# A change to a kernel

A Trainium2 kernel in raw Bass. Each change is traced through the code before it is run; then its result is given, and at the end why.

## The inputs

From the reference program:

~~~python
kernel_name = 'mk_vit_tower_d1_tok_img1024_r4_3a5fec'
~~~

The reference program's inputs, by name, type and shape:

~~~text
x: float32 [32, 3, 96, 96]
L0_tok_W_lin: float32 [256, 768]
L0_tok_b_lin: float32 [256]
L0_tok_class_token: float32 [1, 1, 256]
L0_tok_position_embeddings: float32 [1, 37, 256]
L0_attn_Wq: float32 [256, 256]
L0_attn_Wk: float32 [256, 256]
L0_attn_Wv: float32 [256, 256]
L0_attn_Wc: float32 [256, 256]
L0_ffn_w1: float32 [1024, 256]
L0_ffn_conv_w: float32 [1024, 1, 3]
L0_ffn_conv_b: float32 [1024]
L0_ffn_w2: float32 [256, 1024]
~~~

## The kernel

This version passes the check below. Parts that the changes do not touch are left out, as marked.

~~~python
import concourse.bass as bass
from concourse import mybir
from contextlib import ExitStack
def vit_tower(nc: bass.Bass, x, w_lin, b_lin, cls, pos, wq, wk, wv, wc, w1, conv_w, conv_b, w2, out):
    fp32 = mybir.dt.float32
    fp32r = mybir.dt.float32r
    bf16 = mybir.dt.bfloat16
    ALU = mybir.AluOpType
    ACT = mybir.ActivationFunctionType
    AX = mybir.AxisListType
    P = 128
    B, C, H, W = x.shape
    D, F = w_lin.shape
    HID = w1.shape[0]
    PS = 16
    HP, WP = H // PS, W // PS
    L = HP * WP + 1
    KF = F // P
    KD = D // P
    KH = HID // P
    HB = 16
    NHALF = B // HB
    GI = 8
    G = B // GI
    T = GI * L
    TI = P // L
    TILES = [(i * L, min(TI, GI - i) * L) for i in range(0, GI, TI)]
    NT = len(TILES)
    R = TI * L
    EPS_LN, EPS_K, EPS_Q = 1e-5, 1e-6, 1e-5
    ROUND = 1.5 * 2.0 ** 23
    QMAX = 127.0
    BANK = 512
    NPAIR = 4
    BY_POOL = (1, 3)
    def step_uses(g):
        f, e = g - 1, g - 2
        att, up, down, nxt = g < G, 0 <= f < G, e >= 0, g + 1 < G
        f2 = [("f2_01", e), ("f2_2", e)] * down
        use = [("v", g), ("q", g)] * att + [("w2T",)] * (g == 1) + [("xqT", f)] * up + [("scale", e)] * down
        use += [("emb01", g + 1)] * (nxt and g > 0) + [("emb2", g + 1)] * nxt
        use += [("x", 1, k) for k in range(KF)] * (g == 0)
        use += [("f1", f, i) for i in range(KH // 2 - 1)] * up + [("wc01", g), ("wc2", g)] * att
        use += [("w1T",)] * (g == 0) + [("f1", f, KH // 2 - 1)] * up + [("f2_01", e), ("f2_2", e)] * down
        use += [("hnT", g + 1), ("k", g + 1)] * nxt
        return use
    ring = [("lin", 0), ("lin", 1)] + [("x", 0, k) for k in range(KF)] + [("emb01", 0), ("emb2", 0), ("wsum",), ("emb01", 1)]
    ring += [("hnT", 0), ("k", 0)]
    ring += [u for g in range(G + 2) for u in step_uses(g)]
    pair_of = {key: n % NPAIR for n, key in enumerate(ring)}
    before = {key: ring[n - NPAIR] for n, key in enumerate(ring) if n >= NPAIR}
    with ExitStack() as ctx:
        def sb(name, shape, dt=fp32):
            return ctx.enter_context(nc.sbuf_tensor(name, shape, dt))
        def sem(name):
            return ctx.enter_context(nc.semaphore(name))
# ... lines 57 to 60 left out
        wq_sb, wk_sb, wv_sb, wc_sb = (sb(n, [P, KD, D]) for n in ("wq_sb", "wk_sb", "wv_sb", "wc_sb"))
# ... lines 62 to 64 left out
        w2T = sb("w2T", [P, KH, D], bf16)
# ... lines 66 to 76 left out
        wmean = sb("wmean", [P, 2])
# ... lines 78 to 82 left out
        o_sb = sb("o_sb", [R, 2, NT, D])
# ... lines 84 to 89 left out
        hnT = sb("hnT", [P, KD, T])
# ... lines 91 to 100 left out
        var2 = sb("var2", [R, NT])
        nmean2 = sb("nmean2", [R, NT])
        rstd2 = sb("rstd2", [R, NT])
# ... lines 104 to 110 left out
        xq = sb("xq", [R, NT, D])
        xq_hi = sb("xq_hi", [P, KD, T], fp32r)
        xq_lo = sb("xq_lo", [P, KD, T], fp32r)
        y = sb("y", [P, KH, T])
        act_h = sb("act_h", [P, KH, T])
        hmax = sb("hmax", [P, T])
        amax2 = sb("amax2", [R, NT])
        amc2 = sb("amc2", [R, NT])
        inv2 = sb("inv2", [R, NT])
        step2 = sb("step2", [R, NT])
        s_rep = sb("s_rep", [R, NT, P])
        s_row = sb("s_row", [P, T])
        z = sb("z", [P, KH, T])
        w1_sb = z[:, :, :].rearrange("p k t -> p (k t)")[:, :KH * D]
        w2_sb = y[:, :, :].rearrange("p k t -> p (k t)")[:, :KD * HID]
        q2 = sb("q2", [P, KH, T], bf16)
        pairs = [ctx.enter_context(nc.psum_tensor(f"pair{i}", [P, 2, BANK], fp32)) for i in range(NPAIR)]
        def pair(key):
            return pairs[pair_of[key]]
# ... lines 130 to 139 left out
        x_ps, emb_ps, hnT_ps, k_ps, v_ps, q_ps, wc_ps, xqT_ps, f1_ps, max_ps, row_ps, f2_ps = (sem(n) for n in (
            "x_ps", "emb_ps", "hnT_ps", "k_ps", "v_ps", "q_ps", "wc_ps", "xqT_ps", "f1_ps", "max_ps", "row_ps",
            "f2_ps"))
# ... lines 143 to 146 left out
        h2_ok, st2_ok, mv2_ok, var2_ok, rstd2_ok, cen_ok, cmax_ok, am1_ok, amc1_ok, inv1_ok, fac1_ok = (
            sem(n) for n in ("h2_ok", "st2_ok", "mv2_ok", "var2_ok", "rstd2_ok", "cen_ok", "cmax_ok", "am1_ok",
                             "amc1_ok", "inv1_ok", "fac1_ok"))
        qr_ok, xq_ok, hi_ok, lo_ok = (sem(n) for n in ("qr_ok", "xq_ok", "hi_ok", "lo_ok"))
        tap1_ok, tap0_ok, conv_ok, silu_ok, hmax_ok, am2_ok, amc2_ok, inv2_ok, step2_ok, rep_ok, row_ok = (
            sem(n) for n in ("tap1_ok", "tap0_ok", "conv_ok", "silu_ok", "hmax_ok", "am2_ok", "amc2_ok", "inv2_ok",
                             "step2_ok", "rep_ok", "row_ok"))
        z_ok, q2_ok, out_ok, mv_init = sem("z_ok"), sem("q2_ok"), sem("out_ok"), sem("mv_init")
        tap2_ok, tap2_added, zv_ok, regrouped, gate_ok = (sem(n) for n in (
            "tap2_ok", "tap2_added", "zv_ok", "regrouped", "gate_ok"))
        def emptied(key):
            what, n = key[0], (key[1] if len(key) > 1 else 0)
            return {
                "lin": (lin_ok, n + 1), "x": (xT_ok, n * KF + key[-1] + 1 if what == "x" else 0),
                "emb01": (h1_ok, n * NT + 2), "emb2": (h1_ok, n * NT + NT), "hnT": (hnT_ok, n + 1),
                "k": (k_ok, n + 1), "v": (kv_ok, n + 1), "q": (tq_ok, n + 1),
                "wc01": (h2_ok, n * NT + 2), "wc2": (h2_ok, n * NT + NT), "xqT": (lo_ok, n + 1),
                "wsum": (wmean_d, 1), "w1T": (w1T_ok, 1), "w2T": (w2T_ok, 1),
                "f1": (conv_ok, n * (KH // 2) + key[-1] + 1 if what == "f1" else 0), "scale": (row_ok, n + 1),
                "f2_01": (out_ok, n * NT + 2), "f2_2": (out_ok, n * NT + NT),
            }[what]
        def by_dve(f):
            return KH // 4 if f == G - 1 else 0
        x_v = x.rearrange("b c (hp p) w -> c b hp (p w)", p=PS)
        xT_v = xT[:, :, :].rearrange("p k (b l) -> p k b l", l=L)
        out_v = out.rearrange("b l d -> (b l) d")
        block = ctx.enter_context(nc.Block())
        @block.sync
# ... lines 175 to 203 left out
        def _(pool):
# ... lines 205 to 221 left out
            def inv_root(var, rstd, var_ok, rstd_ok, g):
                pool.wait_ge(var_ok, g + 1)
                nc.gpsimd.tensor_tensor(rstd[:, :], var[:, :], minus_half[:R, :], ALU.pow).then_inc(rstd_ok, 1)
            def regroup(half):
                for c in range(C):
                    pool.wait_ge(x_in[half][c], 16)
                    pool.wait_ge(x_ps, (half - 1) * KF + (c + 1) * KF // C)
                    nc.gpsimd.tensor_scalar(x_r[:, c, :, :].rearrange("r w (p q) -> r w p q", q=PS),
                                            x_sb[:, c, :].rearrange("r (p w q) -> r w p q", p=PS, q=PS), 1.0, 1.0,
                                            ALU.mult, ALU.mult).then_inc(regrouped, 1)
# ... lines 232 to 238 left out
            def centre(g):
                if g >= 1:
                    pool.wait_ge(qr_ok, g * NT)
                pool.wait_ge(var2_ok, g + 1)
                for j, (t0, n) in enumerate(TILES):
                    nc.gpsimd.tensor_scalar(cen[:n, j, :], h2[:n, g % 3, j, :], nmean2[:n, j:j + 1], 1.0, ALU.add,
                                            ALU.mult).then_inc(cen_ok, 1)
            def gate(g):
                pool.wait_ge(tq_ok, g + 1)
                nc.gpsimd.tensor_scalar(tq[:, :, :], tq[:, :, :], 1.0, 1.0, ALU.add, ALU.mult).then_inc(gate_ok, 1)
                pool.wait_ge(gate_ok, g + 1)
                pool.wait_ge(kvsum_ok, g + 1)
                if g >= 1:
                    pool.wait_ge(o_ok, g)
                nc.gpsimd.tensor_tensor(mix[:, :, :], kvsum[:, :, :], tq[:, :, :], ALU.mult).then_inc(mix_ok, 1)
            def round_tokens(g):
                if g >= 1:
                    pool.wait_ge(xqT_ps, g)
                pool.wait_ge(fac1_ok, g + 1)
                for j, (t0, n) in enumerate(TILES):
                    pool.wait_ge(qr_ok, g * NT + j + 1)
                    nc.gpsimd.tensor_scalar(xq[:n, j, :], qr[:n, j, :], -ROUND, step1[:n, j:j + 1], ALU.add,
                                            ALU.mult).then_inc(xq_ok, 1)
            def add_last_tap(f, i):
                pool.wait_ge(conv_ok, f * (KH // 2) + i + 1)
                yv, uv = (t[:, 2 * i:2 * i + 2, :].rearrange("p k (i l) -> p k i l", l=L)[:, :, :, :L - 1]
                          for t in (y, act_h))
                nc.gpsimd.tensor_tensor(yv, yv, uv, ALU.add).then_inc(tap2_added, 1)
            def scale_hidden(f):
                pool.wait_ge(row_ok, f + 1)
                for i in range(by_dve(f), KH // 2):
                    if f >= 1:
                        pool.wait_ge(q2_ok, KH // 2 * (f - 1) + i + 1)
                    nc.gpsimd.tensor_tensor(z[:, 2 * i:2 * i + 2, :], act_h[:, 2 * i:2 * i + 2, :],
                                            s_row[:, :].unsqueeze(1).to_broadcast([P, 2, T]),
                                            ALU.mult).then_inc(z_ok, 1)
            pool.wait_ge(small_ok, 1)
            inv_root(var1, rstd1, var1_ok, rstd1_ok, 0)
            normalise(0)
            pool.wait_ge(wscale_ok, 1)
            for n, (w_sb, w_in, r_d) in enumerate(((w1_sb, w1_in, w1r_d), (w2_sb, w2_in, w2r_d))):
                pool.wait_ge(w_in, 16)
                nc.gpsimd.tensor_scalar(w_sb[:, :], w_sb[:, :], wscale[:, n:n + 1], ROUND, ALU.mult,
                                        ALU.add).then_inc(r_d, 1)
                pool.wait_ge(r_d, 1)
                nc.gpsimd.tensor_scalar(w_sb[:, :], w_sb[:, :], -ROUND, 1.0, ALU.add, ALU.mult).then_inc(r_d, 1)
            regroup(1)
            for g in range(G + 2):
                f, e = g - 1, g - 2
                if 0 <= f < G:
                    round_tokens(f)
                if g < G:
                    gate(g)
                if e >= 0:
                    scale_hidden(e)
                if g + 1 < G:
                    inv_root(var1, rstd1, var1_ok, rstd1_ok, g + 1)
                    normalise(g + 1)
                if 0 <= f < G:
                    for i in BY_POOL:
                        add_last_tap(f, i)
                if g < G:
                    centre(g)
                    inv_root(var2, rstd2, var2_ok, rstd2_ok, g)
        @block.tensor
        def _(pe):
            def take(key):
                if key in before:
                    pe.wait_ge(*emptied(before[key]))
                return pair(key)
            def transpose_lin():
# ... lines 310 to 319 left out
            def transpose_x(half):
                for k in range(KF):
                    c, f0 = k // 2, (k % 2) * P
                    pe.wait_ge(regrouped if half else patches_ok, c + 1)
                    ps = take(("x", half, k))
                    n = HB * HP
# ... lines 326 to 329 left out
            def embed(g, j):
                t0, n = TILES[j]
                pe.wait_ge(xT_ok, KF * (g * GI // HB + 1))
                ps = take(("emb01" if j == 0 else "emb2", g)) if j != 1 else pair(("emb01", g))
                for k in range(KF):
                    last = nc.tensor.matmul(ps[:n, j % 2, :D], xT[:, k, g * T + t0:g * T + t0 + n], linT[:, k, :],
                                            start=(k == 0), stop=(k == KF - 1))
                last.then_inc(emb_ps, 1)
            def to_channels(g, key, src, src_ok, signal):
                ps = take((key, g))
                for j, (t0, n) in enumerate(TILES):
                    pe.wait_ge(src_ok, g * NT + j + 1)
                    for d in range(KD):
                        last = nc.tensor.transpose(ps[:, d, t0:t0 + n], src[:n, j, d * P:(d + 1) * P], ident[:n, :n])
                last.then_inc(signal, 1)
            def project(g, key, w_sb, signal):
                ps = take((key, g))
                pe.wait_ge(hnT_ok, g + 1)
                for e in range(KD):
                    for d in range(KD):
                        last = nc.tensor.matmul(ps[:, e, :T], w_sb[:, d, e * P:(e + 1) * P], hnT[:, d, :],
                                                start=(d == 0), stop=(d == KD - 1))
                last.then_inc(signal, 1)
            def attn_out(g):
                pe.wait_ge(o_ok, g + 1)
                for j, (t0, n) in enumerate(TILES):
                    if j != 1:
                        ps = take(("wc01" if j == 0 else "wc2", g))
                    for d in range(KD):
                        last = nc.tensor.matmul(ps[:n, j % 2, :D], o_t[:, d, t0:t0 + n], wc_sb[:, d, :],
                                                start=(d == 0), stop=(d == KD - 1))
                    last.then_inc(wc_ps, 1)
            def ffn_up(f, i):
                if i == 0:
                    pe.wait_ge(lo_ok, f + 1)
                    pe.wait_ge(w1T_ok, 1)
                ps = take(("f1", f, i))
                for b in range(2):
                    n = 0
                    for part in (xq_hi, xq_lo):
                        for d in range(KD):
                            last = nc.tensor.matmul(ps[:, b, :T], w1T[:, d, 2 * i + b, :], part[:, d, :],
                                                    start=(n == 0), stop=(n == 2 * KD - 1))
                            n += 1
                last.then_inc(f1_ps, 1)
            def ffn_max(f):
                pe.wait_ge(hmax_ok, f + 1)
                ps = take(("scale", f))
                for j, (t0, n) in enumerate(TILES):
                    last = nc.tensor.transpose(ps[:n, 0, j * P:(j + 1) * P], hmax[:, t0:t0 + n], ident[:, :])
                last.then_inc(max_ps, 1)
            def ffn_row(f):
                pe.wait_ge(rep_ok, f + 1)
                ps = pair(("scale", f))
                for j, (t0, n) in enumerate(TILES):
                    last = nc.tensor.transpose(ps[:, 1, t0:t0 + n], s_rep[:n, j, :], ident[:n, :n])
                last.then_inc(row_ps, 1)
            def ffn_down(f):
                pe.wait_ge(w2T_ok, 1)
                banks = [take(("f2_01", f))[:, 0], pair(("f2_01", f))[:, 1], take(("f2_2", f))[:, 0]]
                for k in range(KH):
                    pe.wait_ge(q2_ok, KH // 2 * f + k // 2 + 1)
                    for ps, (t0, n) in zip(banks, TILES):
                        last = nc.tensor.matmul(ps[:n, :D], q2[:, k, t0:t0 + n], w2T[:, k, :],
                                                start=(k == 0), stop=(k == KH - 1))
                        if k == KH - 1:
                            last.then_inc(f2_ps, 1)
            def weight_sum():
                pe.wait_ge(wabs_ok, 2)
                pe.wait_ge(ones_ok, 1)
                ps = take(("wsum",))
                nc.tensor.matmul(ps[:, 0, 0:2], ones[:, :], wabs[:, :], start=True, stop=True).then_inc(wsum_ps, 1)
            def transpose_up_weights():
                pe.wait_ge(identb_ok, 1)
# ... lines 404 to 424 left out
            weight_sum()
            embed(1, 0)
            embed(1, 1)
            pe.wait_ge(attn_w_in, 48)
            to_channels(0, "hnT", hn, hn_ok, hnT_ps)
            project(0, "k", wk_sb, k_ps)
            for g in range(G + 2):
                f, e = g - 1, g - 2
                if g < G:
                    project(g, "v", wv_sb, v_ps)
                    project(g, "q", wq_sb, q_ps)
                if g == 1:
                    transpose_down_weights()
                if 0 <= f < G:
                    to_channels(f, "xqT", xq, xq_ok, xqT_ps)
                if e >= 0:
                    ffn_max(e)
                if g == G:
                    ffn_up(f, 0)
                if 0 < g < G - 1:
                    embed(g + 1, 0)
                    embed(g + 1, 1)
                if e >= 0:
                    ffn_row(e)
                if g + 1 < G:
                    embed(g + 1, 2)
                if g == 0:
                    transpose_x(1)
                if 0 <= f < G:
                    for i in range(g == G, KH // 2 - 1):
                        ffn_up(f, i)
                if g == 0:
                    pe.wait_ge(wc_in, 16)
                if g < G:
                    attn_out(g)
                if g == 0:
                    transpose_up_weights()
                if 0 <= f < G:
                    ffn_up(f, KH // 2 - 1)
                if e >= 0:
                    ffn_down(e)
                if g + 1 < G:
                    to_channels(g + 1, "hnT", hn, hn_ok, hnT_ps)
                    project(g + 1, "k", wk_sb, k_ps)
        @block.scalar
        def _(act):
            act.wait_ge(xT_zero, 1)
            for n in range(2):
                k0, k1 = 4 * n, min(4 * n + 4, KF)
                act.wait_ge(lin_ps, n + 1)
                nb = (k1 - k0) // 2
                nc.scalar.copy(linT[:, k0:k1, :].rearrange("p (b k) d -> p b (k d)", b=nb),
                               pair(("lin", n))[:, :nb, :]).then_inc(lin_ok, 1)
            def collect_x(half):
                for k in range(KF):
                    act.wait_ge(x_ps, half * KF + k + 1)
                    n = HB * HP
                    for b in range(2):
# ... lines 483 to 486 left out
                    last.then_inc(xT_ok, 1)
            def evacuate(key, ps_ready, count, dst, done):
                act.wait_ge(ps_ready, count)
                nc.scalar.copy(dst, pair(key)[:, :, :T]).then_inc(done, 1)
            def keys_exp(g):
                act.wait_ge(k_ps, g + 1)
                if g >= 1:
                    act.wait_ge(ksum_ok, g)
                nc.scalar.activation(k_sb[:, :, :], pair(("k", g))[:, :, :T], ACT.Exp).then_inc(k_ok, 1)
            def query_tanh(g):
                act.wait_ge(q_ps, g + 1)
                if g >= 1:
                    act.wait_ge(o_ok, g)
                nc.scalar.activation(tq[:, :, :], pair(("q", g))[:, :, :T], ACT.Tanh, scale=0.5).then_inc(tq_ok, 1)
            def scale_tokens(g):
                act.wait_ge(fac1_ok, g + 1)
                if g >= 1:
                    act.wait_ge(xq_ok, g * NT)
                for j, (t0, n) in enumerate(TILES):
                    nc.scalar.activation(qr[:n, j, :], cen[:n, j, :], ACT.Identity, bias=round_sb[:n, :],
                                         scale=fac1[:n, j:j + 1]).then_inc(qr_ok, 1)
            def conv_middle(f, i):
                act.wait_ge(f1_ps, f * (KH // 2) + i + 1)
                if f >= 1:
                    act.wait_ge(silu_ok, (f - 1) * (KH // 2) + i + 1)
                for b in range(2):
                    k = 2 * i + b
                    nc.scalar.activation(y[:, k, :], pair(("f1", f, i))[:, b, :T], ACT.Identity, bias=cb_sb[:, k:k + 1],
                                         scale=cw_sb[:, k, 1:2]).then_inc(tap1_ok, 1)
                if i in BY_POOL:
                    if f >= 1:
                        act.wait_ge(z_ok, (f - 1) * (KH // 2) + i + 1)
                        act.wait_ge(hmax_ok, f)
                    for b in range(2):
                        k = 2 * i + b
                        src = pair(("f1", f, i))[:, b, :T].rearrange("p (i l) -> p i l", l=L)[:, :, 1:]
                        dst = act_h[:, k, :].rearrange("p (i l) -> p i l", l=L)[:, :, :L - 1]
                        nc.scalar.activation(dst, src, ACT.Copy, scale=cw_sb[:, k, 2:3]).then_inc(tap2_ok, 1)
            def silu(f, i):
                act.wait_ge(conv_ok, f * (KH // 2) + i + 1)
                if i in BY_POOL:
                    act.wait_ge(tap2_added, f * len(BY_POOL) + BY_POOL.index(i) + 1)
                if f >= 1:
                    act.wait_ge(z_ok, (f - 1) * (KH // 2) + i + 1)
                    act.wait_ge(hmax_ok, f)
                nc.scalar.activation(act_h[:, 2 * i:2 * i + 2, :], y[:, 2 * i:2 * i + 2, :],
                                     ACT.Silu).then_inc(silu_ok, 1)
            def scale_row(f):
                act.wait_ge(inv2_ok, f + 1)
                nc.scalar.copy(s_rep[:, :, :], inv2[:, :].unsqueeze(2).to_broadcast([R, NT, P])).then_inc(rep_ok, 1)
                act.wait_ge(row_ps, f + 1)
                if f >= 1:
                    act.wait_ge(z_ok, f * (KH // 2))
                nc.scalar.copy(s_row[:, :], pair(("scale", f))[:, 1, :T]).then_inc(row_ok, 1)
            def weight_sums():
                for n, (w_sb, w_in, magnitudes) in enumerate(((w1_sb, w1_in, act_h), (w2_sb, w2_in, q2))):
                    act.wait_ge(w_in, 16)
                    nc.scalar.activation(magnitudes[:, :, :].rearrange("p k t -> p (k t)")[:, :KH * D], w_sb[:, :], ACT.Abs, accum_out=wabs[:, n:n + 1]).then_inc(wabs_ok, 1)
            def collect_hi(g):
                act.wait_ge(xqT_ps, g + 1)
                if g >= 1:
                    act.wait_ge(f1_ps, g * (KH // 2))
                nc.scalar.copy(xq_hi[:, :, :], pair(("xqT", g))[:, :, :T]).then_inc(hi_ok, 1)
            collect_x(0)
            weight_sums()
            act.wait_ge(conv_in, 32)
            def keys(g):
                if g >= 1:
                    act.wait_ge(q_ps, g)
                evacuate(("hnT", g), hnT_ps, g + 1, hnT[:, :, :], hnT_ok)
                keys_exp(g)
            keys(0)
            for g in range(G + 2):
                f, e = g - 1, g - 2
                if 0 <= f < G:
                    scale_tokens(f)
                if g < G:
                    query_tanh(g)
                if g == 0:
                    collect_x(1)
                    act.wait_ge(w1T_ps, 1)
                    nc.scalar.copy(w1T[:, :, :, :].rearrange("p d k c -> p d (k c)"),
                                   pair(("w1T",))[:, :, :].bitcast(bf16)).then_inc(w1T_ok, 1)
                if g == 1:
                    act.wait_ge(w2T_ps, 1)
                    nc.scalar.copy(w2T[:, :, :].rearrange("p (a b) d -> p a (b d)", a=2),
                                   pair(("w2T",))[:, :, :].bitcast(bf16)).then_inc(w2T_ok, 1)
                if 0 <= f < G:
                    collect_hi(f)
                if e >= 0 and g != G:
                    scale_row(e)
                if 0 <= f < G:
                    for i in range(KH // 2):
                        conv_middle(f, i)
                        if g == G and i == 0:
                            scale_row(e)
                        if f == G - 1 and i >= 1:
                            silu(f, i - 1)
                if g + 1 < G:
                    keys(g + 1)
                if 0 <= f < G:
                    for i in range(KH // 2 if f < G - 1 else 0):
                        silu(f, i)
                    if f == G - 1:
                        silu(f, KH // 2 - 1)
        @block.vector
        def _(dve):
            def regroup(half):
                for c in range(C):
                    dve.wait_ge(x_in[half][c], 16)
                    nc.vector.tensor_copy(x_r[:, c, :, :].rearrange("r w (p q) -> r w p q", q=PS),
                                          x_sb[:, c, :].rearrange("r (p w q) -> r w p q", p=PS, q=PS)).then_inc(
                                              patches_ok, 1)
            def embed_add(g, j):
                    t0, n = TILES[j]
                    if g >= 2:
                        dve.wait_ge(h2_ok, (g - 1) * NT)
                    dve.wait_ge(emb_ps, g * NT + j + 1)
                    ps = pair(("emb01" if j < 2 else "emb2", g))
                    nc.vector.tensor_tensor(h1[:n, g % 2, j, :], ps[:n, j % 2, :D], pos_sb[:n, :], ALU.add).then_inc(h1_ok, 1)
            def moments(g, src, src_ok, st, mvv, nmean, var, st_ok, mv_ok, var_ok):
# ... lines 608 to 614 left out
                nc.vector.tensor_scalar(nmean[:, :], mvv[:, :, 0], -1.0, None, ALU.mult)
                nc.vector.tensor_scalar(var[:, :], mvv[:, :, 1], EPS_LN, None, ALU.add).then_inc(var_ok, 1)
            def key_values(g):
                dve.wait_ge(v_ps, g + 1)
                dve.wait_ge(k_ok, g + 1)
                nc.vector.tensor_tensor(kv_sb[:, :, :], pair(("v", g))[:, :, :T], k_sb[:, :, :], ALU.mult).then_inc(kv_ok, 1)
                first = k_sb[:, :, :].rearrange("p d (i l) -> p d i l", l=L)[:, :, :, 0]
                dve.wait_ge(kv_ok, g + 1)
                nc.vector.tensor_scalar(first, first, EPS_K, None, ALU.add).then_inc(keps_ok, 1)
            def running_sums(g):
                dve.wait_ge(start_ok, 1)
                dve.wait_ge(keps_ok, g + 1)
                nc.vector.tensor_tensor_scan(ksum[:, :, :].rearrange("p d t -> p (d t)"), image_start[:, :],
                                             k_sb[:, :, :].rearrange("p d t -> p (d t)"), 0.0, ALU.mult,
                                             ALU.add).then_inc(ksum_ok, 1)
                nc.vector.tensor_tensor_scan(kvsum[:, :, :].rearrange("p d t -> p (d t)"), image_start[:, :],
                                             kv_sb[:, :, :].rearrange("p d t -> p (d t)"), 0.0, ALU.mult,
                                             ALU.add).then_inc(kvsum_ok, 1)
# ... lines 633 to 645 left out
            def residual(g):
                if g >= 3:
                    dve.wait_ge(out_ok, (g - 2) * NT)
                for j, (t0, n) in enumerate(TILES):
                    dve.wait_ge(wc_ps, g * NT + j + 1)
                    ps = pair(("wc01" if j < 2 else "wc2", g))
                    nc.vector.scalar_tensor_tensor(h2[:n, g % 3, j, :], ps[:n, j % 2, :D], 0.5, h1[:n, g % 2, j, :], ALU.mult,
                                                   ALU.add).then_inc(h2_ok, 1)
            def token_scales(g):
                for j, (t0, n) in enumerate(TILES):
                    dve.wait_ge(cen_ok, g * NT + j + 1)
                    nc.vector.tensor_reduce(cmax[:n, j:j + 1], cen[:n, j, :], AX.X, ALU.max,
                                            apply_absolute_value=True).then_inc(cmax_ok, 1)
                dve.wait_ge(rstd2_ok, g + 1)
                dve.wait_ge(cmax_ok, g * NT + NT)
                if g >= 1:
                    dve.wait_ge(xq_ok, g * NT)
                nc.vector.tensor_tensor(amax1[:, :], cmax[:, :], rstd2[:, :], ALU.mult).then_inc(am1_ok, 1)
                dve.wait_ge(am1_ok, g + 1)
                nc.vector.tensor_scalar(step1[:, :], amax1[:, :], EPS_Q, 1.0 / QMAX, ALU.max, ALU.mult).then_inc(amc1_ok, 1)
                dve.wait_ge(amc1_ok, g + 1)
                nc.vector.reciprocal(inv1[:, :], step1[:, :]).then_inc(inv1_ok, 1)
                dve.wait_ge(inv1_ok, g + 1)
                nc.vector.tensor_tensor(fac1[:, :], inv1[:, :], rstd2[:, :], ALU.mult)
                nc.vector.tensor_scalar(step1[:, :], step1[:, :], wmean[:R, 0:1], None, ALU.mult).then_inc(fac1_ok, 1)
            def collect_lo(g):
                dve.wait_ge(hi_ok, g + 1)
                nc.vector.tensor_tensor(xq_lo[:, :, :], pair(("xqT", g))[:, :, :T], xq_hi[:, :, :].bitcast(fp32),
                                        ALU.subtract).then_inc(lo_ok, 1)
            def conv_sides(f, i):
                ps = pair(("f1", f, i))
                yv = y[:, :, :].rearrange("p k (i l) -> p k i l", l=L)
                if i in BY_POOL:
                    dve.wait_ge(tap2_ok, 2 * (f * len(BY_POOL) + BY_POOL.index(i) + 1))
                for b in range(2):
                    k, v = 2 * i + b, ps[:, b, :T].rearrange("p (i l) -> p i l", l=L)
                    dve.wait_ge(tap1_ok, f * KH + k + 1)
                    last = nc.vector.scalar_tensor_tensor(yv[:, k, :, 1:], v[:, :, :L - 1], cw_sb[:, k, 0:1],
                                                          yv[:, k, :, 1:], ALU.mult, ALU.add)
                    if i not in BY_POOL:
                        last.then_inc(tap0_ok, 1)
                if i not in BY_POOL:
                    done = f * (KH - 2 * len(BY_POOL)) + 2 * sum(m not in BY_POOL for m in range(i))
                    for b in range(2):
                        k, v = 2 * i + b, ps[:, b, :T].rearrange("p (i l) -> p i l", l=L)
                        dve.wait_ge(tap0_ok, done + b + 1)
                        last = nc.vector.scalar_tensor_tensor(yv[:, k, :, :L - 1], v[:, :, 1:], cw_sb[:, k, 2:3],
                                                              yv[:, k, :, :L - 1], ALU.mult, ALU.add)
                last.then_inc(conv_ok, 1)
            def hidden_max(f):
                dve.wait_ge(silu_ok, (f + 1) * (KH // 2))
                if f >= 1:
                    dve.wait_ge(max_ps, f)
                nc.vector.tensor_reduce(hmax[:, :], act_h[:, :, :].rearrange("p k t -> p t k"), AX.X, ALU.max,
                                        apply_absolute_value=True).then_inc(hmax_ok, 1)
            def hidden_scales(f):
                dve.wait_ge(max_ps, f + 1)
                ps = pair(("scale", f))
                for j, (t0, n) in enumerate(TILES):
                    last = nc.vector.tensor_reduce(amax2[:n, j:j + 1], ps[:n, 0, j * P:(j + 1) * P], AX.X, ALU.max)
                last.then_inc(am2_ok, 1)
                dve.wait_ge(am2_ok, f + 1)
                nc.vector.tensor_scalar(amc2[:, :], amax2[:, :], EPS_Q, 1.0 / QMAX, ALU.max, ALU.mult).then_inc(amc2_ok, 1)
                dve.wait_ge(amc2_ok, f + 1)
                nc.vector.reciprocal(inv2[:, :], amc2[:, :]).then_inc(inv2_ok, 1)
                nc.vector.tensor_scalar(step2[:, :], amc2[:, :], wmean[:R, 1:2], None, ALU.mult).then_inc(step2_ok, 1)
            def quantise_hidden(f):
                for i in range(by_dve(f)):
                    dve.wait_ge(row_ok, f + 1)
                    nc.vector.tensor_tensor(z[:, 2 * i:2 * i + 2, :], act_h[:, 2 * i:2 * i + 2, :],
                                            s_row[:, :].unsqueeze(1).to_broadcast([P, 2, T]),
                                            ALU.mult).then_inc(zv_ok, 1)
                for i in range(KH // 2):
                    if i < by_dve(f):
                        dve.wait_ge(zv_ok, i + 1)
                    else:
                        dve.wait_ge(z_ok, f * (KH // 2) + i + 1 - by_dve(f))
# ... lines 723 to 726 left out
            def finish(f):
                dve.wait_ge(step2_ok, f + 1)
                for j, (t0, n) in enumerate(TILES):
                    dve.wait_ge(f2_ps, f * NT + j + 1)
                    if f >= 2:
                        dve.wait_ge(stored[f % 2], 16 * NT * (f // 2))
                    ps = pair(("f2_01" if j < 2 else "f2_2", f))
                    nc.vector.scalar_tensor_tensor(o_sb[:n, f % 2, j, :], ps[:n, j % 2, :D], step2[:n, j:j + 1],
                                                   h2[:n, f % 3, j, :], ALU.mult, ALU.add).then_inc(out_ok, 1)
            regroup(0)
            for t in (mv, mv2, cmax, amax2):
                last = nc.vector.memset(t[:, :, :] if len(t.shape) == 3 else t[:, :], 1.0)
            last.then_inc(mv_init, 1)
            dve.wait_ge(mv_init, 1)
            def first_moments(g):
                moments(g, h1, h1_ok, stats, mv, nmean1, var1, st1_ok, mv1_ok, var1_ok)
            def second_moments(g):
                moments(g, h2, h2_ok, stats2, mv2, nmean2, var2, st2_ok, mv2_ok, var2_ok)
            def clip_weights(w_sb, wqq, r_d, ok):
                dve.wait_ge(r_d, 2)
                nc.vector.tensor_scalar(wqq[:, :, :].rearrange("p a b -> p (a b)"), w_sb[:, :], 1.0, -1.0, ALU.min,
                                        ALU.max).then_inc(ok, 1)
            dve.wait_ge(pos_ok, 1)
            for j in range(NT):
# ... lines 751 to 753 left out
            nc.vector.tensor_scalar(wmean[:, :], pair(("wsum",))[:, 0, 0:2], 1.0 / (HID * D), 1e-5, ALU.mult,
                                    ALU.max).then_inc(wmean_d, 1)
            dve.wait_ge(wmean_d, 1)
            nc.vector.reciprocal(wscale[:, :], wmean[:, :]).then_inc(wscale_ok, 1)
            embed_add(1, 0)
            embed_add(1, 1)
            for g in range(G + 2):
                f, e = g - 1, g - 2
                if 0 <= f < G:
                    token_scales(f)
                if g < G:
                    key_values(g)
                    running_sums(g)
                if e >= 0:
                    hidden_max(e)
                if 0 <= f < G:
                    collect_lo(f)
                if e >= 0:
                    hidden_scales(e)
                if g < G:
                    running_mean(g)
                if g + 1 < G:
                    first_moments(g + 1)
                if g == 0:
                    clip_weights(w1_sb, w1q, w1r_d, w1q_ok)
                if 0 <= f < G:
                    conv_sides(f, 0)
                    conv_sides(f, 1)
                if e >= 0:
                    quantise_hidden(e)
                if 0 <= f < G:
                    conv_sides(f, 2)
                if g < G:
                    residual(g)
                if 0 <= f < G:
                    conv_sides(f, 3)
                if g < G:
                    second_moments(g)
                if e >= 0:
                    finish(e)
                if g == 0:
                    clip_weights(w2_sb, w2q, w2r_d, w2q_ok)
_INS = ['x', 'L0_tok_W_lin', 'L0_tok_b_lin', 'L0_tok_class_token', 'L0_tok_position_embeddings', 'L0_attn_Wq',
        'L0_attn_Wk', 'L0_attn_Wv', 'L0_attn_Wc', 'L0_ffn_w1', 'L0_ffn_conv_w', 'L0_ffn_conv_b', 'L0_ffn_w2']
_OUTS = [((32, 37, 256), 'float32')]
def kernel(**inputs):
    import numpy as _np
    import concourse.bacc as _bacc
    from concourse import mybir as _mybir
# ... lines 803 to 805 left out
    for name in _INS:
        a = _np.ascontiguousarray(inputs[name])
        arrays[f"in_{name}_dram"] = a
        args.append(nc.dram_tensor(f"in_{name}_dram", a.shape, _mybir.dt.from_np(a.dtype), kind="ExternalInput").ap())
    for i, (shape, dtype) in enumerate(_OUTS):
        dt = _mybir.dt.from_np(_np.dtype(dtype))
        args.append(nc.dram_tensor(f"out_{i}_dram", shape, dt, kind="ExternalOutput").ap())
# ... lines 813 to 817 left out
~~~

## The check

Each version is built for the chip and then run in the instruction-level simulator with its race detector on. The run must end, and the outputs must be finite and agree with the reference within bounds. A version can fail by a data race, a semaphore race, a deadlock, NaN or inf, wrong values, a read of memory that it has not written, or a refusal by the build. The simulator fills memory that was never written with NaN and refuses most reads of bytes that still belong to an earlier tile. The race detector takes semaphore waits and drains, with what follows from them, as order. Queue order serves between TensorE's matmuls and transposes, except in the row-tile case below; on another engine it does not order a compute instruction's write after an earlier compute instruction's read, whatever the distance. It also counts as data races, when nothing orders them, two engines on one PSUM bank and 32-partition quadrant, reads included; two matmuls from different row tiles of one tiling mode into one bank and quadrant; and two Pool instructions in which different Q7 cores both read or both write the same 16 partitions, the cores being counted from each operand's start partition. A wait on an engine's compute instruction covers its earlier compute instructions. Most reads of SBUF or PSUM bytes last written under another tensor's name are refused, padding included.

## Change 1, to the kernel above

~~~diff
--- before.py
+++ after.py
@@ -35,18 +35,18 @@
     BY_POOL = (1, 3)
     def step_uses(g):
         f, e = g - 1, g - 2
-        att, up, down, nxt = g < G, 0 <= f < G, e >= 0, g + 1 < G
-        f2 = [("f2_01", e), ("f2_2", e)] * down
-        use = [("v", g), ("q", g)] * att + [("w2T",)] * (g == 1) + [("xqT", f)] * up + [("scale", e)] * down
+        up, down, nxt = f >= 0, e >= 0, g + 1 < G
+        use = [("v", g), ("q", g)] + [("w2T",)] * (g == 1) + [("xqT", f)] * up + [("scale", e)] * down
         use += [("emb01", g + 1)] * (nxt and g > 0) + [("emb2", g + 1)] * nxt
         use += [("x", 1, k) for k in range(KF)] * (g == 0)
-        use += [("f1", f, i) for i in range(KH // 2 - 1)] * up + [("wc01", g), ("wc2", g)] * att
+        use += [("f1", f, i) for i in range(KH // 2 - 1)] * up + [("wc01", g), ("wc2", g)]
         use += [("w1T",)] * (g == 0) + [("f1", f, KH // 2 - 1)] * up + [("f2_01", e), ("f2_2", e)] * down
-        use += [("hnT", g + 1), ("k", g + 1)] * nxt
-        return use
-    ring = [("lin", 0), ("lin", 1)] + [("x", 0, k) for k in range(KF)] + [("emb01", 0), ("emb2", 0), ("wsum",), ("emb01", 1)]
-    ring += [("hnT", 0), ("k", 0)]
-    ring += [u for g in range(G + 2) for u in step_uses(g)]
+        return use + [("hnT", g + 1), ("k", g + 1)] * nxt
+    ring = [("lin", 0), ("lin", 1)] + [("x", 0, k) for k in range(KF)]
+    ring += [("emb01", 0), ("emb2", 0), ("wsum",), ("emb01", 1), ("hnT", 0), ("k", 0)]
+    ring += [u for g in range(G) for u in step_uses(g)]
+    ring += [("xqT", G - 1), ("f1", G - 1, 0), ("f1", G - 1, 1), ("scale", G - 2), ("f1", G - 1, 2), ("f1", G - 1, 3)]
+    ring += [("scale", G - 1), ("f2_01", G - 2), ("f2_2", G - 2), ("f2_01", G - 1), ("f2_2", G - 1)]
     pair_of = {key: n % NPAIR for n, key in enumerate(ring)}
     before = {key: ring[n - NPAIR] for n, key in enumerate(ring) if n >= NPAIR}
     with ExitStack() as ctx:
@@ -114,6 +114,7 @@
         y = sb("y", [P, KH, T])
         act_h = sb("act_h", [P, KH, T])
         hmax = sb("hmax", [P, T])
+        hmax_a = hnT[:, 0, :]
         amax2 = sb("amax2", [R, NT])
         amc2 = sb("amc2", [R, NT])
         inv2 = sb("inv2", [R, NT])
@@ -152,8 +153,8 @@
             sem(n) for n in ("tap1_ok", "tap0_ok", "conv_ok", "silu_ok", "hmax_ok", "am2_ok", "amc2_ok", "inv2_ok",
                              "step2_ok", "rep_ok", "row_ok"))
         z_ok, q2_ok, out_ok, mv_init = sem("z_ok"), sem("q2_ok"), sem("out_ok"), sem("mv_init")
-        tap2_ok, tap2_added, zv_ok, regrouped, gate_ok = (sem(n) for n in (
-            "tap2_ok", "tap2_added", "zv_ok", "regrouped", "gate_ok"))
+        tap2_ok, tap2_added, zv_ok, regrouped, gate_ok, hmaxh_ok = (sem(n) for n in (
+            "tap2_ok", "tap2_added", "zv_ok", "regrouped", "gate_ok", "hmaxh_ok"))
         def emptied(key):
             what, n = key[0], (key[1] if len(key) > 1 else 0)
             return {
@@ -165,6 +166,8 @@
                 "f1": (conv_ok, n * (KH // 2) + key[-1] + 1 if what == "f1" else 0), "scale": (row_ok, n + 1),
                 "f2_01": (out_ok, n * NT + 2), "f2_2": (out_ok, n * NT + NT),
             }[what]
+        def by_pool(f, i):
+            return i in BY_POOL and f < G - 1
         def by_dve(f):
             return KH // 4 if f == G - 1 else 0
         x_v = x.rearrange("b c (hp p) w -> c b hp (p w)", p=PS)
@@ -283,23 +286,29 @@
                 pool.wait_ge(r_d, 1)
                 nc.gpsimd.tensor_scalar(w_sb[:, :], w_sb[:, :], -ROUND, 1.0, ALU.add, ALU.mult).then_inc(r_d, 1)
             regroup(1)
-            for g in range(G + 2):
+            for g in range(G):
                 f, e = g - 1, g - 2
-                if 0 <= f < G:
+                if f >= 0:
                     round_tokens(f)
-                if g < G:
-                    gate(g)
+                gate(g)
                 if e >= 0:
                     scale_hidden(e)
                 if g + 1 < G:
                     inv_root(var1, rstd1, var1_ok, rstd1_ok, g + 1)
                     normalise(g + 1)
-                if 0 <= f < G:
-                    for i in BY_POOL:
-                        add_last_tap(f, i)
-                if g < G:
+                if g < G - 1:
+                    if f >= 0:
+                        for i in BY_POOL:
+                            add_last_tap(f, i)
                     centre(g)
                     inv_root(var2, rstd2, var2_ok, rstd2_ok, g)
+            add_last_tap(G - 2, BY_POOL[0])
+            centre(G - 1)
+            inv_root(var2, rstd2, var2_ok, rstd2_ok, G - 1)
+            add_last_tap(G - 2, BY_POOL[1])
+            round_tokens(G - 1)
+            scale_hidden(G - 2)
+            scale_hidden(G - 1)
         @block.tensor
         def _(pe):
             def take(key):
@@ -428,19 +437,16 @@
             pe.wait_ge(attn_w_in, 48)
             to_channels(0, "hnT", hn, hn_ok, hnT_ps)
             project(0, "k", wk_sb, k_ps)
-            for g in range(G + 2):
+            for g in range(G):
                 f, e = g - 1, g - 2
-                if g < G:
-                    project(g, "v", wv_sb, v_ps)
-                    project(g, "q", wq_sb, q_ps)
+                project(g, "v", wv_sb, v_ps)
+                project(g, "q", wq_sb, q_ps)
                 if g == 1:
                     transpose_down_weights()
-                if 0 <= f < G:
+                if f >= 0:
                     to_channels(f, "xqT", xq, xq_ok, xqT_ps)
                 if e >= 0:
                     ffn_max(e)
-                if g == G:
-                    ffn_up(f, 0)
                 if 0 < g < G - 1:
                     embed(g + 1, 0)
                     embed(g + 1, 1)
@@ -450,22 +456,32 @@
                     embed(g + 1, 2)
                 if g == 0:
                     transpose_x(1)
-                if 0 <= f < G:
-                    for i in range(g == G, KH // 2 - 1):
+                if f >= 0:
+                    for i in range(KH // 2 - 1):
                         ffn_up(f, i)
                 if g == 0:
                     pe.wait_ge(wc_in, 16)
-                if g < G:
-                    attn_out(g)
+                attn_out(g)
                 if g == 0:
                     transpose_up_weights()
-                if 0 <= f < G:
+                if f >= 0:
                     ffn_up(f, KH // 2 - 1)
                 if e >= 0:
                     ffn_down(e)
                 if g + 1 < G:
                     to_channels(g + 1, "hnT", hn, hn_ok, hnT_ps)
                     project(g + 1, "k", wk_sb, k_ps)
+            to_channels(G - 1, "xqT", xq, xq_ok, xqT_ps)
+            ffn_up(G - 1, 0)
+            ffn_up(G - 1, 1)
+            ffn_max(G - 2)
+            ffn_up(G - 1, 2)
+            ffn_row(G - 2)
+            ffn_up(G - 1, 3)
+            ffn_max(G - 1)
+            ffn_down(G - 2)
+            ffn_row(G - 1)
+            ffn_down(G - 1)
         @block.scalar
         def _(act):
             act.wait_ge(xT_zero, 1)
@@ -513,7 +529,7 @@
                     k = 2 * i + b
                     nc.scalar.activation(y[:, k, :], pair(("f1", f, i))[:, b, :T], ACT.Identity, bias=cb_sb[:, k:k + 1],
                                          scale=cw_sb[:, k, 1:2]).then_inc(tap1_ok, 1)
-                if i in BY_POOL:
+                if by_pool(f, i):
                     if f >= 1:
                         act.wait_ge(z_ok, (f - 1) * (KH // 2) + i + 1)
                         act.wait_ge(hmax_ok, f)
@@ -524,7 +540,7 @@
                         nc.scalar.activation(dst, src, ACT.Copy, scale=cw_sb[:, k, 2:3]).then_inc(tap2_ok, 1)
             def silu(f, i):
                 act.wait_ge(conv_ok, f * (KH // 2) + i + 1)
-                if i in BY_POOL:
+                if by_pool(f, i):
                     act.wait_ge(tap2_added, f * len(BY_POOL) + BY_POOL.index(i) + 1)
                 if f >= 1:
                     act.wait_ge(z_ok, (f - 1) * (KH // 2) + i + 1)
@@ -556,12 +572,11 @@
                 evacuate(("hnT", g), hnT_ps, g + 1, hnT[:, :, :], hnT_ok)
                 keys_exp(g)
             keys(0)
-            for g in range(G + 2):
+            for g in range(G):
                 f, e = g - 1, g - 2
-                if 0 <= f < G:
+                if f >= 0:
                     scale_tokens(f)
-                if g < G:
-                    query_tanh(g)
+                query_tanh(g)
                 if g == 0:
                     collect_x(1)
                     act.wait_ge(w1T_ps, 1)
@@ -571,24 +586,33 @@
                     act.wait_ge(w2T_ps, 1)
                     nc.scalar.copy(w2T[:, :, :].rearrange("p (a b) d -> p a (b d)", a=2),
                                    pair(("w2T",))[:, :, :].bitcast(bf16)).then_inc(w2T_ok, 1)
-                if 0 <= f < G:
+                if f >= 0:
                     collect_hi(f)
-                if e >= 0 and g != G:
+                if e >= 0:
                     scale_row(e)
-                if 0 <= f < G:
+                if f >= 0:
                     for i in range(KH // 2):
                         conv_middle(f, i)
-                        if g == G and i == 0:
-                            scale_row(e)
-                        if f == G - 1 and i >= 1:
+                        if g == G - 1 and i >= 1:
                             silu(f, i - 1)
                 if g + 1 < G:
                     keys(g + 1)
-                if 0 <= f < G:
-                    for i in range(KH // 2 if f < G - 1 else 0):
-                        silu(f, i)
-                    if f == G - 1:
-                        silu(f, KH // 2 - 1)
+                    if f >= 0:
+                        for i in range(KH // 2):
+                            silu(f, i)
+            scale_tokens(G - 1)
+            collect_hi(G - 1)
+            silu(G - 2, 3)
+            conv_middle(G - 1, 0)
+            conv_middle(G - 1, 1)
+            silu(G - 1, 0)
+            scale_row(G - 2)
+            conv_middle(G - 1, 2)
+            silu(G - 1, 1)
+            conv_middle(G - 1, 3)
+            silu(G - 1, 2)
+            silu(G - 1, 3)
+            scale_row(G - 1)
         @block.vector
         def _(dve):
             def regroup(half):
@@ -675,29 +699,40 @@
             def conv_sides(f, i):
                 ps = pair(("f1", f, i))
                 yv = y[:, :, :].rearrange("p k (i l) -> p k i l", l=L)
-                if i in BY_POOL:
+                if by_pool(f, i):
                     dve.wait_ge(tap2_ok, 2 * (f * len(BY_POOL) + BY_POOL.index(i) + 1))
                 for b in range(2):
                     k, v = 2 * i + b, ps[:, b, :T].rearrange("p (i l) -> p i l", l=L)
                     dve.wait_ge(tap1_ok, f * KH + k + 1)
                     last = nc.vector.scalar_tensor_tensor(yv[:, k, :, 1:], v[:, :, :L - 1], cw_sb[:, k, 0:1],
                                                           yv[:, k, :, 1:], ALU.mult, ALU.add)
-                    if i not in BY_POOL:
+                    if not by_pool(f, i):
                         last.then_inc(tap0_ok, 1)
-                if i not in BY_POOL:
-                    done = f * (KH - 2 * len(BY_POOL)) + 2 * sum(m not in BY_POOL for m in range(i))
+                if not by_pool(f, i):
+                    done = f * (KH - 2 * len(BY_POOL)) + 2 * sum(not by_pool(f, m) for m in range(i))
                     for b in range(2):
                         k, v = 2 * i + b, ps[:, b, :T].rearrange("p (i l) -> p i l", l=L)
                         dve.wait_ge(tap0_ok, done + b + 1)
                         last = nc.vector.scalar_tensor_tensor(yv[:, k, :, :L - 1], v[:, :, 1:], cw_sb[:, k, 2:3],
                                                               yv[:, k, :, :L - 1], ALU.mult, ALU.add)
                 last.then_inc(conv_ok, 1)
-            def hidden_max(f):
-                dve.wait_ge(silu_ok, (f + 1) * (KH // 2))
+            def hidden_max(f, halves=False):
+                def over(k0, k1, to):
+                    return nc.vector.tensor_reduce(to, act_h[:, k0:k1, :].rearrange("p k t -> p t k"), AX.X,
+                                                   ALU.max, apply_absolute_value=True)
+                if not halves:
+                    dve.wait_ge(silu_ok, (f + 1) * (KH // 2))
                 if f >= 1:
                     dve.wait_ge(max_ps, f)
-                nc.vector.tensor_reduce(hmax[:, :], act_h[:, :, :].rearrange("p k t -> p t k"), AX.X, ALU.max,
-                                        apply_absolute_value=True).then_inc(hmax_ok, 1)
+                if halves:
+                    dve.wait_ge(silu_ok, f * (KH // 2) + KH // 4)
+                    over(0, KH // 2, hmax_a).then_inc(hmaxh_ok, 1)
+                    dve.wait_ge(silu_ok, (f + 1) * (KH // 2))
+                    over(KH // 2, KH, hmax[:, :]).then_inc(hmaxh_ok, 1)
+                    dve.wait_ge(hmaxh_ok, 2)
+                    nc.vector.tensor_tensor(hmax[:, :], hmax[:, :], hmax_a, ALU.max).then_inc(hmax_ok, 1)
+                else:
+                    over(0, KH, hmax[:, :]).then_inc(hmax_ok, 1)
             def hidden_scales(f):
                 dve.wait_ge(max_ps, f + 1)
                 ps = pair(("scale", f))
@@ -757,42 +792,59 @@
             nc.vector.reciprocal(wscale[:, :], wmean[:, :]).then_inc(wscale_ok, 1)
             embed_add(1, 0)
             embed_add(1, 1)
-            for g in range(G + 2):
+            for g in range(G):
                 f, e = g - 1, g - 2
-                if 0 <= f < G:
+                if f >= 0:
                     token_scales(f)
-                if g < G:
-                    key_values(g)
-                    running_sums(g)
+                key_values(g)
+                running_sums(g)
                 if e >= 0:
                     hidden_max(e)
-                if 0 <= f < G:
+                if f >= 0:
                     collect_lo(f)
                 if e >= 0:
                     hidden_scales(e)
-                if g < G:
-                    running_mean(g)
+                running_mean(g)
                 if g + 1 < G:
                     first_moments(g + 1)
                 if g == 0:
                     clip_weights(w1_sb, w1q, w1r_d, w1q_ok)
-                if 0 <= f < G:
+                if f >= 0:
                     conv_sides(f, 0)
                     conv_sides(f, 1)
-                if e >= 0:
-                    quantise_hidden(e)
-                if 0 <= f < G:
-                    conv_sides(f, 2)
-                if g < G:
+                if g < G - 1:
+                    if e >= 0:
+                        quantise_hidden(e)
+                    if f >= 0:
+                        conv_sides(f, 2)
                     residual(g)
-                if 0 <= f < G:
-                    conv_sides(f, 3)
-                if g < G:
+                    if f >= 0:
+                        conv_sides(f, 3)
                     second_moments(g)
-                if e >= 0:
-                    finish(e)
+                    if e >= 0:
+                        finish(e)
                 if g == 0:
                     clip_weights(w2_sb, w2q, w2r_d, w2q_ok)
+            residual(G - 1)
+            second_moments(G - 1)
+            conv_sides(G - 2, 2)
+            quantise_hidden(G - 3)
+            token_scales(G - 1)
+            conv_sides(G - 2, 3)
+            finish(G - 3)
+            collect_lo(G - 1)
+            hidden_max(G - 2)
+            conv_sides(G - 1, 0)
+            hidden_scales(G - 2)
+            conv_sides(G - 1, 1)
+            conv_sides(G - 1, 2)
+            conv_sides(G - 1, 3)
+            hidden_max(G - 1, halves=True)
+            quantise_hidden(G - 2)
+            hidden_scales(G - 1)
+            finish(G - 2)
+            quantise_hidden(G - 1)
+            finish(G - 1)
 _INS = ['x', 'L0_tok_W_lin', 'L0_tok_b_lin', 'L0_tok_class_token', 'L0_tok_position_embeddings', 'L0_attn_Wq',
         'L0_attn_Wk', 'L0_attn_Wv', 'L0_attn_Wc', 'L0_ffn_w1', 'L0_ffn_conv_w', 'L0_ffn_conv_b', 'L0_ffn_w2']
 _OUTS = [((32, 37, 256), 'float32')]
~~~

### Trace

1. Hunks in order.
 - Ring: step uses now run for g < G, with a hand-written tail. It sets PSUM pairs and `before`.
 - `hmax_a = hnT[:, 0, :]`: new view of SBUF `hnT`.
 - `hmaxh_ok`: new semaphore.
 - `by_pool(f, i)`: false for the last group.
 - Pool: loop to G, then a tail of taps, centre, root, `round_tokens(G - 1)`, `scale_hidden(G - 2)`, `scale_hidden(G - 1)`.
 - PE: loop to G, then a tail that moves `ffn_max`, `ffn_row`, `ffn_down`.
 - ACT: `by_pool` in `conv_middle` and `silu`; loop to G, then a tail mixing `silu`, `conv_middle`, `scale_row`.
 - DVE: `conv_sides` with `by_pool`; `hidden_max` with halves; loop to G, then a tail.

2. Sizes. The output is (32, 37, 256), so L = 37, D = 256, KD = 2, G = 32 // 8 = 4, T = 296, TI = 3, and TILES has heights 111, 111, 74, so NT = 3. The tail names f1 indices 0 to 3, so KH // 2 = 4 and KH = 8. The last loop trip is g = 3 with f = 2, e = 1. The tail handles f = 3 and e = 2, 3.

3. Does the ring match the PE order? Trip 3 takes v3, q3, xqT2, scale1, f1(2,0..2), wc01 3, wc2 3, f1(2,3), f2_01 1, f2_2 1. The tail takes xqT3, f1(3,0), f1(3,1), scale2, f1(3,2), f1(3,3), scale3, f2_01 2, f2_2 2, f2_01 3, f2_2 3. `ffn_row` uses `pair` and takes nothing. Both lists equal the ring. Predecessors four back: scale2 after f2_2 1 (`out_ok` 6), f1(3,1) after f2_01 1 (`out_ok` 5), f2_01 2 after scale2 (`row_ok` 3), f2_2 3 after scale3 (`row_ok` 4). The pairs are consistent.

4. Does trip 3 run into the tail without a stall? DVE does conv_sides (2,0), (2,1), then `residual(3)`. That needs `wc_ps` up to 12, and `attn_out(3)` needs `row_ok` 2 (scale1) and `conv_ok` 9 (f1(2,0)), both earlier. `second_moments(3)` gives `var2_ok` 4. Pool does `add_last_tap(2,1)` on `conv_ok` 10, then `centre(3)` and the root. DVE does conv_sides (2,2), `quantise_hidden(1)` on `z_ok` 8, and `token_scales(3)` on `cen_ok` 12 and `rstd2_ok` 4. ACT has `silu(2,1)` on `tap2_added` 5, which Pool supplies, and conv_middle (2,3) on `z_ok` 8 from `scale_hidden(1)`. All of these are met.

5. Next stretch. `scale_tokens(3)` waits `fac1_ok` 4 and `xq_ok` 9; both come. `round_tokens(3)` on Pool follows `add_last_tap(2,3)` on `conv_ok` 12, and DVE conv_sides (2,3) supplies that. PE xqT3 gives `xqT_ps` 4, `collect_hi(3)` gives `hi_ok` 4, and `collect_lo(3)` gives `lo_ok` 4. `finish(1)` waits `f2_ps` 6 from `ffn_down(1)`, which needs `conv_ok` 11 and `q2_ok` 8. This closes too.

6. ACT tail from there: `silu(G - 2, 3)` is silu(2,3), giving `silu_ok` 12. Then conv_middle(3,0) and (3,1): they wait on `f1_ps` 13, 14 and `silu_ok` 9, 10, and `by_pool(3, 1)` is false, so the `z_ok` wait inside is skipped. Next comes `silu(G - 1, 0)`, and only after it `scale_row(G - 2)`.

7. Can silu(3,0) start before scale_row(2)? Its body still has `act.wait_ge(z_ok, (f - 1) * (KH // 2) + i + 1)`. With f = 3, i = 0 this is `z_ok` >= 2 * 4 + 0 + 1 = 9. The only increments of `z_ok` are in `scale_hidden`: trip 2 gives 4 for group 0, trip 3 gives 4 for group 1, total 8. `by_dve(1)` and `by_dve(2)` are 0, so the ninth is the first instruction of `scale_hidden(2)`.

8. `scale_hidden(2)` opens with `pool.wait_ge(row_ok, f + 1)`, that is 3. `row_ok` is raised only in `scale_row`, once a call: scale_row(0) in trip 2, scale_row(1) in trip 3, so 2 so far. The third is scale_row(2), which stands after silu(3,0) in ACT's own stream. The circle: ACT silu(3,0) waits for Pool's ninth `z_ok`, Pool waits for the third `row_ok`, and that waits for ACT to pass silu(3,0). The Trainium skill's overview gives each engine its own instruction stream, and its PSUM page calls the ScalarE queue strict FIFO, so scale_row(2) cannot pass the waiting silu.

9. Could another path raise `z_ok` to 9? The DVE's share uses `zv_ok`, and only for group 3. The old order had `scale_row(e)` after conv_middle(3,0) and before silu(3,0), so this circle did not exist there. The dependency is real as well: silu(3,0) overwrites `act_h`, which `scale_hidden(2)` still has to read.

10. Remaining places, halves: `hmax_a` lies in `hnT`, same tensor name, last read by the group 3 projections. DVE passes waits on later work before writing it. First half: `silu_ok` 14 covers k 0..3; second: 16. `hmaxh_ok` 2 orders the maximum. It closes, though `silu_ok` 14 is never reached. Tap counts: `done` for f = 3 starts at 3 * 4 = 12, equal to the 4 per earlier group, so that is sound.

11. `step2` has one copy, `[R, NT]`. DVE runs `hidden_scales(G - 1)` before `finish(G - 2)`, so finish(2) reads the buffer after group 3 has overwritten it, and its `step2_ok` 3 and `f2_ps` 7 waits do not cover that write. This is a second fault: an unordered write and read, or wrong scales for group 2. DVE meets it only after `hidden_max(G - 1, halves=True)`, which needs `silu_ok` 14, while `silu_ok` stops at 12.

12. Is any race met before the stop? The write of `step2` in hidden_scales(2) follows finish(1) through `max_ps` 3 and `out_ok` 6. `step1` and `qr` are guarded by `xq_ok` 9. `h2` slot 0 is reused after `out_ok` 3. Nothing unordered shows in the printed lines. Part of `quantise_hidden`, `running_mean` and `moments` is left out, but no unseen part there could place scale_row(2) earlier on ACT.

13. Weighing: the circle between ACT and Pool at silu(3,0) is certain on every schedule and precedes the `step2` fault. The forecast is a deadlock in the tail, with ACT waiting on `z_ok` 9 and Pool on `row_ok` 3.

Verdict before the run: it deadlocks (chance of passing: 2 in 100).

### Result

The version deadlocked.

~~~text
DeadlockException: Deadlock detected!
simulate(): machine quiescent with 35 timeline(s) still parked — deadlock:
  core 0 I-1296: parked on SemWait { wait: SyncWait { sync_type: semaphore, id: 196, ant_name: Some("z_ok"), wait_mode: sem_ge_imm, wait_value: Some(9), wait_reg: None }, receive_overhead_ns: 4 }
  core 0 I-1827: parked on SemWait { wait: SyncWait { sync_type: semaphore, id: 185, ant_name: Some("tap1_ok"), wait_mode: sem_ge_imm, wait_value: Some(29), wait_reg: None }, receive_overhead_ns: 7 }
  core 0 I-277: parked on SemWait { wait: SyncWait { sync_type: semaphore, id: 195, ant_name: Some("row_ok"), wait_mode: sem_ge_imm, wait_value: Some(3), wait_reg: None }, receive_overhead_ns: 8 }
  core 0 I-90: parked on SemWait { wait: SyncWait { sync_type: semaphore, id: 198, ant_name: Some("out_ok"), wait_mode: sem_ge_imm, wait_value: Some(7), wait_reg: None }, receive_overhead_ns: 0 }
[cut]
~~~

## Trying a fix

Steps 7 and 8 found it: I-1296 is silu(3,0) at z_ok 9, I-277 scale_hidden(2) at row_ok 3; scale_row(2) must precede silu(3,0). Step 11's overwritten `step2` is mended too: finish(2) moves before hidden_scales(3). The message is cut after out_ok 7.

~~~diff
--- before.py
+++ after.py
@@ -606,6 +606,6 @@
             conv_middle(G - 1, 0)
             conv_middle(G - 1, 1)
+            scale_row(G - 2)
             silu(G - 1, 0)
-            scale_row(G - 2)
             conv_middle(G - 1, 2)
             silu(G - 1, 1)
@@ -842,6 +842,6 @@
             hidden_max(G - 1, halves=True)
             quantise_hidden(G - 2)
+            finish(G - 2)
             hidden_scales(G - 1)
-            finish(G - 2)
             quantise_hidden(G - 1)
             finish(G - 1)
~~~

scale_row(2) needs inv2_ok 3 and row_ps 3, which conv_middle(3,0), lo_ok 4 and earlier work supply, so row_ok 3 frees Pool and z_ok reaches 9. finish(2) needs f2_ps 9, which quantise_hidden(2) and ffn_down(2) supply without hidden_scales(3). The wait on amc2_ok 4 covers finish(2)'s reads before `step2` is written. The remaining risk is a race in the tail, likely only in left-out lines, that the deadlock hid. Chance of passing: 87 in 100.

The patched version passed the check.

The run confirms that both moves together pass; it was not run on a chip. The first move cures the deadlock, and the second rests on the code, since no run tested it alone. That second move gives up an overlap: `hidden_scales(G - 1)` now stands behind `finish(G - 2)` and its wait for `f2_ps` 9. By the code, a `step2` with one part per group parity would keep the change's order.

## Why change 1 failed

Each engine's stream is in order, so a call that a wait depends on, directly or through another engine, must not stand behind that wait in the same stream. Before the change `scale_row(e)` preceded the last group's silus. For `step2`, a single copy must be read before the next group rewrites it; the old loop ran `finish(G - 2)` a trip before `hidden_scales(G - 1)`.

A chip would hang too: the circle is in the program, and the debugging page names an unsatisfiable set of semaphore waits as a cause of hangs.

The trace in hindsight. The forecast was right, and steps 7 and 8 decided it. Recounted: the ring predecessors of step 3, `tap2_added` 5, `done` 12 and `silu_ok` 14 all hold. Step 12 rests partly on left-out lines and says so; the printed part of the message names no race, and the patched version, which has the same code up to the stop, passed. The second fault, of step 11, is real in the code, but no run reached it: the failing version stopped earlier.

To carry over. When the tail of a software pipeline is reordered by hand, take each wait of a moved call, count the increments already possible, and check that no call on which the next one depends, directly or through other engines, sits later on the same in-order engine. Also check that a single-copy buffer is not rewritten for the next group before the moved consumer reads it.
